# A change to a kernel

A Trainium2 kernel in raw Bass. Each change is traced through the code before it is run; then its result is given, and at the end why.

## The inputs

From the reference program:

~~~python
kernel_name = 'mk_xattn_ffn_d1_seqx_r2_d0a17a'
~~~

The reference program's inputs, by name, type and shape:

~~~text
x: float32 [4, 1024, 1024]
ctx_2048: float32 [4, 1024, 1024]
mask_Bx1xS2_ff0: float32 [4, 1, 1024]
L0_ffn_router_w: float32 [32, 1024]
L0_ffn_e_bias: float32 [32]
L0_ffn_W_gate: float32 [32, 1024, 512]
L0_ffn_W_up: float32 [32, 1024, 512]
L0_ffn_W_down: float32 [32, 512, 1024]
L0_ffn_shared_gate: float32 [1024, 1024]
L0_ffn_shared_up: float32 [1024, 1024]
L0_ffn_shared_down: float32 [1024, 1024]
~~~

## The kernel

This version passes the check below. Parts that the changes do not touch are left out, as marked.

~~~python
from contextlib import ExitStack
import numpy as np
import concourse.bass as bass
from concourse import mybir
ALU = mybir.AluOpType
ACT = mybir.ActivationFunctionType
AX = mybir.AxisListType
F32 = mybir.dt.float32
F16 = mybir.dt.float16
BF16 = mybir.dt.bfloat16
I32 = mybir.dt.int32
U32 = mybir.dt.uint32
P = 128
# ... lines 14 to 21 left out
X_SCALE = 2.0 ** 10
# ... lines 23 to 28 left out
def moe_kernel(nc, x, ctx_in, mask, router_t, e_bias, w_gate, w_up, w_down, sh_gate, sh_up, sh_down, out,
               xn_dram, slot_dram):
    T, D = x.shape
    E = router_t.shape[1]
    SI = sh_gate.shape[1]
    I = SI // 2
    TOPK, NGRP, TOPG = 4, 8, 3
    EPG = E // NGRP
    C = -(-(5 * T) // (4 * E))
    HC = C // 2
    TC = C - P
    TQ = P // TC
    TD = D // TQ
    G = 256
    NT = G // P
    GROUPS = T // G
    KD = D // P
    KS = SI // P
    KI = I // P
    BATCH_TILES = 8
    HALF = 512
    CH = 4
    XCHUNKS = T // (CH * P)
    CCHUNKS = XCHUNKS - 2
    COLS = 2 * E
    with ExitStack() as stack:
        def sb(name, shape, dt):
            return stack.enter_context(nc.sbuf_tensor(name, shape, dt))
        def sem(name):
            return stack.enter_context(nc.semaphore(name))
        W = sb("W", [P, 49152], F16)
        BIG = sb("BIG", [P, 24576], BF16)
        X = sb("X", [P, 2 * NT * D], F32)
        FR = sb("FR", [P, 4096], F32)
        XT = sb("XT", [P, 2 * KD * G], F16)
# ... lines 64 to 85 left out
        sc1 = sb("sc1", [P, 16], F32)
# ... lines 87 to 116 left out
        tab = sb("tab", [P, E, 2, 2], F32)
        tok = sb("tok", [P, E], F32)
        quarter = sb("quarter", [P, 1], F32)
        gidx = sb("gidx", [P, COLS], U32)
# ... lines 121 to 125 left out
        PS = [stack.enter_context(nc.psum_tensor(f"ps{i}", [P, 512], F32)) for i in range(8)]
        def wview(at, k, n):
            return W[:, at:at + k * n].rearrange("p (k n) -> p k n", k=k)
        SW = [[wview((2 * m + v) * 8192, 8, 1024) for v in range(2)] for m in range(3)]
        EW = [[[wview(b * 24576 + (2 * m + v) * 4096, KI if m == 2 else KD, D if m == 2 else I) for v in range(2)]
# ... lines 131 to 137 stand in the diff
        lift_x = XT[:, :].bitcast(F32)
        lift_ctx = [HH[:, :].bitcast(F32), W[:, 24576:28672].bitcast(F32)]
        ew_stage = [BIG[:, 4096 * m:4096 * (m + 1)].bitcast(F32) for m in range(6)]
        xbuf = [X[:, b * NT * D:(b + 1) * NT * D].rearrange("p (t d) -> p t d", t=NT) for b in range(2)]
        xn = [FR[:, j * D:(j + 1) * D] for j in range(NT)]
        xqT = FR[:, 2048:3072].bitcast(BF16).rearrange("p (k t) -> p k t", k=KD)
# ... lines 144 to 146 left out
        xT = [XT[:, v * KD * G:(v + 1) * KD * G].rearrange("p (k t) -> p k t", k=KD) for v in range(2)]
# ... lines 148 to 164 left out
        xn_quarters = xn_dram.rearrange("t (c d) -> (t c) d", c=TQ)
        peak_row = lg[0:1, 0:P]
        peak_in = [PS[n][0:1, 0:P] for n in range(2)]
        peak_out = [PS[n][:, P:P + 1] for n in range(2)]
        logit_ps = PS[2][:, 0:G]
        score_ps = PS[3][:, 0:NT * E]
        pos_ps = PS[5][:, 0:NT * E].rearrange("p (t e) -> p t e", t=NT)
        ld_small = sem("ld_small")
# ... lines 173 to 179 stand in the diff
        ld_ew = [sem(f"ld_ew{m}") for m in range(6)]
        ld_xg = [sem(f"ld_xg{b}") for b in range(2)]
        st_init = sem("st_init")
        st_xn = [sem(f"st_xn{j}") for j in range(NT)]
        st_out = [sem(f"st_out{b}") for b in range(2)]
        st_slot = sem("st_slot")
        st_y = [sem(f"st_y{b}") for b in range(2)]
        consts_ready = sem("consts_ready")
        pool_step = sem("pool_step")
        x_sum, x_mean, x_square, x_norm, p1_done = map(sem, ("x_sum", "x_mean", "x_square", "x_norm", "p1_done"))
        a_lift = sem("a_lift")
        amax_ready, x_root, peak_across, peak_spread, peak_back, scales_ready = map(
            sem, ("amax_ready", "x_root", "peak_across", "peak_spread", "peak_back", "scales_ready"))
        sw_hi, sw_lo, rw_hi, rw_lo = map(sem, ("sw_hi", "sw_lo", "rw_hi", "rw_lo"))
        pe_gu, pe_xq, pe_xa, pe_xt, pe_dn, pe_lg, pe_lt, pe_pos = map(
            sem, ("pe_gu", "pe_xq", "pe_xa", "pe_xt", "pe_dn", "pe_lg", "pe_lt", "pe_pos"))
        a_v, a_cv, a_xq, a_xn, a_xh, a_sig, a_hh, a_lg, a_sc = map(
            sem, ("a_v", "a_cv", "a_xq", "a_xn", "a_xh", "a_sig", "a_hh", "a_lg", "a_sc"))
        d_pos = sem("d_pos")
        d_q, d_cq, d_x2, d_var, d_nb, d_xl, d_t, d_h, d_hl, d_out, d_picks, d_route, d_chain = map(
            sem, ("d_q", "d_cq", "d_x2", "d_var", "d_nb", "d_xl", "d_t", "d_h", "d_hl", "d_out", "d_picks",
                  "d_route", "d_chain"))
        a_hi, d_lo, t_xq, t_xn = map(sem, ("a_hi", "d_lo", "t_xq", "t_xn"))
        p_xm, p_rs, p_carry = map(sem, ("p_xm", "p_rs", "p_carry"))
        x_gu, x_xt, x_dn, x_hi, x_lo, x_sig, x_hh, x_xh, x_y, x_t, x_h, x_hl, x_xl = map(
            sem, ("x_gu", "x_xt", "x_dn", "x_hi", "x_lo", "x_sig", "x_hh", "x_xh", "x_y", "x_t", "x_h",
                  "x_hl", "x_xl"))
        def wait(eng, s, value):
            if isinstance(value, int) and value <= 0:
                return
            eng.wait_ge(s, value)
# ... lines 211 to 214 left out
        class Chain:
            def __init__(self, eng, s):
                self.eng, self.s, self.before, self.n = eng, s, 0, 0
            def do(self, ins):
                ins.then_inc(self.s, 1)
                self.n += 1
            def sync(self):
                self.eng.wait_ge(self.s, self.before + self.n)
            def link(self, ins):
                self.do(ins)
                self.sync()
            def close(self):
# ... lines 227 to 233 stand in the diff
        PEAKS = [("b", 0), ("x", 0), ("x", 1), ("b", 1), ("x", 2), ("c", 0), ("x", 3), ("c", 1), ("x", 4), ("c", 2),
                 ("x", 5), ("c", 3), ("x", 6), ("c", 4), ("c", 5), ("x", 7), ("b", 2), ("b", 3)]
        RING = [piece for piece in LOADS if piece[0] != "b"]
        RING_PEAKS = [piece for piece in PEAKS if piece[0] != "b"]
        def p1_at(piece):
            return RING.index(piece) % 6
        def p1_loads(piece):
            n = RING.index(piece)
            return sum(q[0] == "c" or q[1] > 1 for q in RING[n % 6:n + 1:6])
# ... lines 243 to 251 stand in the diff
            return (PS[2 + s][:, :] if s < 2 else et_tail).rearrange("p (k t) -> p k t", k=4 if s < 2 else KD)
        def rows(dram, start, count):
            return dram[bass.ds(start, count), :]
        block = stack.enter_context(nc.Block())
        @block.sync
        def _(sp):
            def p1_load(piece):
# ... lines 259 to 263 left out
                if kind == "x" and c < 2:
                    for t in range(CH):
                        at = (c * CH + t) * P
                        sp.dma_start(p1_slot[n][:, t * D:(t + 1) * D], x[at:at + P, :]).then_inc(ld_first[c * CH + t], 16)
# ... lines 268 to 271 left out
                sp.dma_start(ctx0[m].rearrange("p (t d) -> p t d", t=2),
                             ctx_in[m * 256:(m + 1) * 256, :].rearrange("(t p) d -> p t d", p=P)).then_inc(ld_c0[m], 16)
            def sw_load(n):
# ... lines 275 to 284 stand in the diff
                             .rearrange("(k p) i -> p k i", p=P)).then_inc(ld_sw[s], 16)
            def x_load(f, b):
                sp.dma_start(xbuf[b], rows(x, f * G, G).rearrange("(t p) d -> p t d", p=P)).then_inc(ld_x[b], 16)
            def ctx_load(t, slot):
                sp.dma_start(ctx_ring[slot], rows(ctx_in, t * P, P)).then_inc(ld_ctx[slot], 16)
            for piece in LOADS:
                if piece[0] == "b":
# ... lines 292 to 294 left out
                if piece == ("x", 4):
                    sp.wait_ge(consts_ready, 2)
                    sp.dma_start(out[T:T + C, :].rearrange("(t p) d -> p t d", p=HC),
                                 zeros.rearrange("p (t d) -> p t d", t=2)).then_inc(st_init, 16)
                    sp.dma_start(slot_dram.rearrange("(e s) w -> e s w", e=E), slot_init).then_inc(st_init, 16)
                if piece == ("c", 5):
                    x_load(0, 0)
            x_load(1, 1)
# ... lines 303 to 309 stand in the diff
            def ew_load(e, m):
                src = rows((w_gate, w_up, w_down)[m // 2], (e * 2 + m % 2) * P, P)
                sp.dma_start(ew_stage[m], src).then_inc(ld_ew[m], 16)
            def xn_stores(f):
                for j in range(NT):
                    wait(sp, a_xn, 2 * f + j + 1)
                    sp.dma_start(rows(xn_dram, f * G + j * P, P), xn[j]).then_inc(st_xn[j], 16)
            def xq_transposes(f):
                for j in range(NT):
                    sp.dma_start_transpose(xqT[:, :, j * P:(j + 1) * P], xq[j]).then_inc(t_xq, 16)
            def xn_stores_and_transposes(f):
                for v, ready in ((0, a_hi), (1, d_lo)):
                    sp.wait_ge(ready, 2 * f)
                    sp.dma_start(rows(xn_dram, f * G + v * P, P), xn[v]).then_inc(st_xn[v], 16)
                    for j in range(NT):
                        sp.dma_start_transpose(xT[v][:, :, j * P:(j + 1) * P], (xh, xl)[v][j]).then_inc(t_xn, 16)
            def group(g, r, front=True, ctx=2):
                first = isinstance(g, int) and g == 0
                if first:
                    sp.wait_ge(d_cq, 8)
                elif front:
# ... lines 331 to 343 stand in the diff
                    sp.wait_ge(d_cq, 9)
                if ctx == 2:
# ... lines 346 to 352 stand in the diff
                    xn_stores_and_transposes(g + 1)
                for j in range(NT):
                    if not front:
# ... lines 356 to 358 left out
                    wait(sp, d_out, 4 * g + 2 * j + 2)
                    sp.dma_start(rows(out, g * G + j * P, P), xbuf[r][:, j, :]).then_inc(st_out[r], 16)
# ... lines 361 to 366 left out
            for g in range(10, GROUPS - 1):
                group(g, g % 2, ctx=max(12 - g, 0))
            sp.wait_ge(pe_xa, 4 * GROUPS)
            for m in range(6):
                if m == 5:
                    sp.wait_ge(t_xn, 64 * (GROUPS - 1))
                ew_load(0, m)
# ... lines 374 to 382 stand in the diff
                ew_load(1, m)
            with sp.Fori(2, E) as e:
                for m in range(6):
                    wait(sp, x_lo, e * 6 + (m - 5))
# ... lines 387 to 390 left out
        def _(pool):
# ... lines 392 to 419 left out
            for c in range(XCHUNKS):
                for h in range(2):
                    cols = slice(c * CH + 2 * h, c * CH + 2 * h + 2)
                    pool.wait_ge(x_sum, 2 * c + h + 1)
                    gp.tensor_scalar(xmean[:, cols], xsum[:, cols], -1.0 / D, None, ALU.mult).then_inc(x_mean, 1)
                cols = slice(c * CH, (c + 1) * CH)
# ... lines 426 to 448 left out
            def fill_slots(g, front):
                pool.wait_ge(d_route, g + 1)
                pool_carry(2 * g + (2 if front else 1))
                for m in range(NT * TOPK):
                    gp.indirect_dma_start(out=slot_dram[:, :],
                                          out_offset=bass.IndirectOffsetOnAxis(ap=dest[:, m:m + 1], axis=0),
                                          in_=payload[:, m, :], in_offset=None,
                                          bounds_check=E * C - 1, oob_is_err=False).then_inc(st_slot, 16)
# ... lines 457 to 468 left out
                group(pair * 2 + 1, 1)
            for g in range(10, GROUPS):
                group(g, g % 2, front=g < GROUPS - 1)
# ... lines 472 to 483 stand in the diff
                gp.tensor_copy(gix[:, 2 * b:2 * b + 2], gidx[:, cols(e)]).then_inc(pool_step, 1)
                pool.wait_ge(pool_step, step)
                pool_carry(carries)
                for dst, src, u in ((xg[b], xn_dram, 0), (xgt[b], xn_quarters, 1)):
                    gp.indirect_dma_start(out=dst, out_offset=None, in_=src[:, :],
                                          in_offset=bass.IndirectOffsetOnAxis(ap=gix[:, 2 * b + u:2 * b + u + 1], axis=0),
                                          bounds_check=src.shape[0] - 1, oob_is_err=False).then_inc(ld_xg[b], 16)
            def scatter(e, b, step, carries):
                gp.tensor_copy(six[:, 2 * b:2 * b + 2], sidx[:, cols(e)]).then_inc(pool_step, 1)
# ... lines 493 to 495 left out
                for src, dst, u in ((ybuf[b], out, 0), (ytail[b], out_quarters, 1)):
                    gp.indirect_dma_start(out=dst[:, :],
                                          out_offset=bass.IndirectOffsetOnAxis(ap=six[:, 2 * b + u:2 * b + u + 1], axis=0),
                                          in_=src, in_offset=None, bounds_check=(T + C) * (TQ if u else 1) - 1,
                                          oob_is_err=True, compute_op=ALU.add).then_inc(st_y[b], 16)
            for j in range(NT):
                pool.wait_ge(st_xn[j], 16 * GROUPS)
            pool.wait_ge(d_lo, 2 * (GROUPS - 1))
# ... lines 504 to 509 stand in the diff
            ch.do(gp.tensor_scalar(wts_cols[:, :, 0:2], tab[:, :, 0, 1].unsqueeze(2).to_broadcast([P, E, 2]), DOWN_PROJ, None,
                                   ALU.mult))
            ch.do(gp.tensor_scalar(wts_cols[:, :, 2], tab[:, :, 1, 1], DOWN_PROJ, None, ALU.mult))
            ch.sync()
            gather(1, 1, SLOT_STEPS + 2, 2 * GROUPS + 1)
            for b in range(2):
                pool.wait_ge(st_out[b], 16 * GROUPS)
            def expert(e, b, more=True):
# ... lines 518 to 528 left out
                else:
                    wait(pool, st_y[1], e * 16)
# ... lines 531 to 556 left out
        def _(act):
            ac = nc.scalar
            def split_hi(n):
# ... lines 560 to 565 left out
                m, k0, k, ih = SW_PIECES[n]
# ... lines 567 to 570 left out
            for c in range(XCHUNKS):
# ... lines 572 to 574 left out
                for t in range(CH):
                    if c < 2:
                        act.wait_ge(ld_first[c * CH + t], 16)
                    n, at = c * CH + t, slot[:, t * D:(t + 1) * D]
                    ins = ac.activation(at, at, ACT.Copy, accum_out=xsum[:, n:n + 1])
# ... lines 580 to 584 left out
                for t in range(CH):
                    if t % 2 == 0:
                        act.wait_ge(x_mean, 2 * c + t // 2 + 1)
                    n, at = c * CH + t, slot[:, t * D:(t + 1) * D]
                    ins = ac.activation(at, at, ACT.Square, bias=xmean[:, n:n + 1], accum_out=xsq[:, n:n + 1])
                    if t % 2:
                        ins.then_inc(x_square, 1)
            def x_scaled(f, b):
                settle(act)
                act.wait_ge(ld_x[b], 16 * (f // 2 + 1) if isinstance(f, int) else (f - b) * 8 + 16)
                for j in range(NT):
# ... lines 596 to 602 left out
                    ac.activation(xn[j], xbuf[b][:, j, :], ACT.Identity, bias=b1[:, bass.ds(n, 1)],
                                  scale=a1[:, bass.ds(n, 1)]).then_inc(a_v, 1)
            def ctx_scaled(view):
                ac.activation(view, view, ACT.Copy, scale=sc1[:, 6:7]).then_inc(a_cv, 1)
            def xq_evac(f):
                wait(act, pe_xa, 4 * f)
                for j in range(NT):
                    act.wait_ge(pe_xq, 2 * f + j + 1)
                    ac.activation(xqT[:, :, j * P:(j + 1) * P],
                                  PS[6 + j][:, :].bitcast(BF16).rearrange("p (k t) -> p k t", k=KD),
                                  ACT.Copy).then_inc(a_xq, 1)
# ... lines 614 to 618 left out
            def xn_hi(f):
                for j in range(NT):
                    act.wait_ge(a_xn, 2 * f + j + 1)
                    ac.activation(xh[j], xn[j], ACT.Copy, scale=X_SCALE).then_inc(a_hi, 1)
            def xt_hi(f):
                for j in range(NT):
# ... lines 625 to 631 stand in the diff
                    act.wait_ge(d_cq, 2 * m - 2)
                ctx_scaled(ctx0[m])
                act.wait_ge(a_cv, m + 1)
                ac.activation(lift_ctx[m % 2], ctx0[m], ACT.Copy, scale=LIFT).then_inc(a_lift, 1)
# ... lines 636 to 638 left out
            for j in range(NT):
                act.wait_ge(a_v, j + 1)
                ac.activation(lift_x[:, j * D:(j + 1) * D], xn[j], ACT.Copy, scale=LIFT).then_inc(a_lift, 1)
# ... lines 642 to 651 left out
            def ring_scaled(slot, count):
                act.wait_ge(ld_ctx[slot], count)
                ctx_scaled(ctx_ring[slot])
            def group(g, r, front=True, ctx=2, weights=None):
# ... lines 656 to 662 stand in the diff
                    ac.activation(sig[ic % 2], PS[ic % 2][:, 0:G], ACT.Sigmoid, scale=UP_PROJ).then_inc(a_sig, 1)
                    act.wait_ge(d_h, 8 * g + ic + 1)
                    if ic == 0:
                        wait(act, pe_dn, 4 * g)
                    ac.activation(hT[0][:, ic, :], h32[ic % 2], ACT.Copy).then_inc(a_hh, 1)
                    if ic == 0:
                        act.wait_ge(pe_lg, g + 1)
                        ac.activation(lg[:, :], logit_ps, ACT.Copy, scale=UP_PROJ).then_inc(a_lg, 1)
                    if ic == 1:
                        act.wait_ge(pe_lt, g + 1)
                        wait(act, d_route, g)
                        ac.activation(s_sb[:, :, :], score_ps.rearrange("p (t e) -> p t e", t=NT),
# ... lines 675 to 680 stand in the diff
                        ring_scaled(0, 16)
                if ctx == 2 and not first:
                    ring_scaled(0, 16 * g + 32)
# ... lines 684 to 696 stand in the diff
            with act.Fori(1, 5) as pair:
                group(pair * 2, 0)
                group(pair * 2 + 1, 1)
            for g in range(10, GROUPS - 1):
                group(g, g % 2, ctx=max(12 - g, 0))
            def ew_hi(e, b, m, first=False):
                act.wait_ge(ld_ew[m], e * 16 + 16)
                if first and m == 0:
                    act.wait_ge(pe_gu, 8 * GROUPS)
                if not first:
                    wait(act, x_gu if m < 4 else x_dn, e * 4 - 4 if m < 4 else e * 3 - 3)
# ... lines 708 to 714 left out
                ac.activation(dst, stage, ACT.Copy, scale=W_SCALE).then_inc(x_hi, 1)
            def et_hi(e):
                for s in range(3):
                    act.wait_ge(x_xt, e * 3 + (s + 1))
                    ac.activation(et_part(eT[0], s), et_bank(s), ACT.Copy, scale=X_SCALE).then_inc(x_xh, 1)
# ... lines 720 to 763 left out
        def _(dve):
# ... lines 765 to 767 left out
            def abs_max(view, col):
                ins = ve.tensor_reduce(amax[:, col:col + 1], view, AX.X, ALU.max, apply_absolute_value=True)
                return ins
            def x_peak(c):
                slot = p1_slot[p1_at(("x", c))]
                for h in range(2):
                    dve.wait_ge(x_square, 2 * c + h + 1)
                    ins = ve.tensor_reduce(xpeak[:, c * CH + 2 * h:c * CH + 2 * h + 2],
# ... lines 776 to 789 left out
            def fp8_scale(n):
                at = 4 * n
# ... lines 792 to 807 left out
            def x_round(f, j, scratch):
                dve.wait_ge(a_v, 2 * f + j + 1)
                if isinstance(f, int) and f == 1:
                    dve.wait_ge(pe_xq, 2)
                else:
                    dve.wait_ge(t_xn, 64 * f - 64)
                wait(dve, d_q, 2 * f + j)
                fp8_round(xn[j], scratch, xq[j]).then_inc(d_q, 1)
# ... lines 816 to 843 left out
            def ctx0_round(m, tiles=2):
                dve.wait_ge(a_lift, 3 + m)
                for t in range(0, 2, tiles):
                    cols = slice(t * D, (t + tiles) * D)
                    fp8_round_lifted(ctx0[m][:, cols], lift_ctx[m % 2][:, cols],
                                     BIG[:, (2 * m + t) * D:(2 * m + t + tiles) * D]).then_inc(d_cq, tiles)
            fp8_scale(1)
            ve.tensor_tensor(sc1[:, 9:10], sc1[:, 3:4], sc1[:, 7:8], ALU.mult).then_inc(scales_ready, 1)
# ... lines 852 to 855 left out
            def split_lo(n):
                s, stage = sw_slot(n)
                m, k0, k, ih = SW_PIECES[n]
                dve.wait_ge(sw_hi, n + 1)
                cut = (slice(None), slice(k0, k0 + k), slice(ih * 512, (ih + 1) * 512))
                ve.scalar_tensor_tensor(out=SW[m][1][cut], in0=stage.rearrange("p (k i) -> p k i", k=k),
                                        scalar=W_SCALE, in1=SW[m][0][cut], op0=ALU.mult,
                                        op1=ALU.subtract).then_inc(sw_lo, 1)
            def add_cross(f, b, j):
                dve.wait_ge(p_xm, 16 * f + 16)
# ... lines 866 to 873 stand in the diff
                for h in range(2):
                    ch.do(ve.bn_stats(st2[:, j, h, :], xbuf[b][:, j, h * HALF:(h + 1) * HALF]))
                ch.sync()
                carry(ve, 1)
                ch.link(ve.bn_aggr(mv2[:, j, :], st2[:, j, :, :]))
                ve.tensor_scalar(ve2[:, j:j + 1], mv2[:, j, 1:2], LN_EPS, None, ALU.add).then_inc(d_var, 1)
            def shift(f, j):
                dve.wait_ge(p_rs, 2 * f + j + 1)
                ve.scalar_tensor_tensor(out=nb2[:, j:j + 1], in0=mv2[:, j, 0:1], scalar=-1.0, in1=rs2[:, j:j + 1],
                                        op0=ALU.mult, op1=ALU.mult).then_inc(d_nb, 1)
            def xn_lo(f, j):
# ... lines 885 to 899 stand in the diff
            ln2_stats(0, 0, 0)
            add_cross(0, 0, 1)
# ... lines 902 to 912 stand in the diff
                ch.link(ve.tensor_tensor(sc[:, :, :], s_sb[:, :, :], bias_sb[:, :].unsqueeze(1).to_broadcast([P, NT, E]),
                                         ALU.add))
                q = sc[:, :, :].rearrange("p t (g i) -> p (t g) i", i=EPG)
                ch.do(ve.tensor_tensor(g_a[:, :], q[:, :, 0], q[:, :, 1], ALU.max))
                ch.do(ve.tensor_tensor(g_b[:, :], q[:, :, 2], q[:, :, 3], ALU.max))
                ch.do(ve.tensor_tensor(g_c[:, :], q[:, :, 0], q[:, :, 1], ALU.add))
                ch.do(ve.tensor_tensor(g_d[:, :], q[:, :, 2], q[:, :, 3], ALU.add))
# ... lines 920 to 976 left out
            def route_slots(g):
# ... lines 978 to 984 left out
                wait(dve, st_slot, g * (16 * NT * TOPK))
# ... lines 986 to 995 left out
                ve.tensor_copy(sc1[:, 10:11], sc1[:, 9:10]).then_inc(d_route, 1)
            def add_shared(g, r, u):
                j, h = u // 2, u % 2
                at = xbuf[r][:, j, h * HALF:(h + 1) * HALF]
                dve.wait_ge(pe_dn, 4 * g + u + 1)
                ve.scalar_tensor_tensor(out=at, in0=PS[4 + u % 2][:, :], scalar=DOWN_PROJ, in1=at, op0=ALU.mult,
                                        op1=ALU.add).then_inc(d_out, 1)
            def ctx_round(g, t, slot, tiles):
                dve.wait_ge(a_cv, tiles - 4)
                wait(dve, pe_xa, 4 * g + 4)
                fp8_round(ctx_ring[slot], M_main, BIG[:, bass.ds((t & 15) * D, D)]).then_inc(d_cq, 1)
# ... lines 1007 to 1015 stand in the diff
                    ve.scalar_tensor_tensor(out=gup, in0=bank[:, G:2 * G], scalar=H_SCALE * UP_PROJ * UP_PROJ,
                                            in1=sig[ic % 2], op0=ALU.mult, op1=ALU.mult).then_inc(d_t, 1)
# ... lines 1018 to 1033 stand in the diff
                        read_positions(g)
                        route_slots(g)
                    dve.wait_ge(a_hh, n + 1)
                    ve.tensor_tensor(hT[1][:, ic, :], h32[ic % 2], hT[0][:, ic, :], ALU.subtract).then_inc(d_hl, 1)
# ... lines 1038 to 1049 stand in the diff
                    route_slots(g)
                if weights:
                    weights(0)
                add_shared(g, r, 0)
                if front:
                    xn_lo(g + 1, 0)
                    xn_lo(g + 1, 1)
                if ctx == 2:
                    if first:
                        ctx_round(0, 8, 0, 10)
                    else:
                        ctx_round(g, 2 * g + 10, 0, 2 * g + 11)
                if weights:
                    weights(1)
                add_shared(g, r, 1)
# ... lines 1065 to 1080 stand in the diff
            group(1, 1)
            ch.close()
            base = ch.before - 2 * STEPS
            with dve.Fori(1, 5) as pair:
                for r in range(2):
                    ch.before, ch.n = pair * (2 * STEPS) + (base + r * STEPS), 0
# ... lines 1087 to 1089 left out
            def ew_lo(e, b, m):
# ... lines 1091 to 1094 left out
                cut = (slice(None), slice((m % 2) * k, (m % 2) * k + k), slice(None))
# ... lines 1096 to 1109 left out
            def expert(e, b, more=True):
                for ic in range(KI):
                    bank = PS[ic % 2]
# ... lines 1113 to 1135 left out
        def _(pe):
            te = nc.tensor
            def product(out_ps, weights, data, chunks, cols, pieces=None):
                (whi, wlo), (xhi, xlo) = weights, data
                steps = [(a, b, k) for k in range(chunks) for a, b in ((whi, xhi), (whi, xlo), (wlo, xhi))]
                for n, (a, b, k) in enumerate(steps):
                    if pieces is not None and n in (0, len(steps) // 2):
                        pe.wait_ge(sw_lo, pieces + 1 + (n > 0))
                    ins = te.matmul(out_ps, a[:, k, cols], b[:, k, :], start=n == 0, stop=n == len(steps) - 1)
                return ins
            def down(out_ps, acts, weights, chunks, toks, cols, last_chunk=None, between=None):
                (hhi, hlo), (whi, wlo) = acts, weights
                steps = [(a, b, k) for k in range(chunks) for a, b in ((hhi, whi), (hhi, wlo), (hlo, whi))]
                for n, (a, b, k) in enumerate(steps):
# ... lines 1150 to 1153 left out
                    ins = te.matmul(out_ps, a[:, k, toks], b[:, k, cols], start=n == 0, stop=n == len(steps) - 1)
                return ins
            def xq_transpose(f):
                wait(pe, d_xl, 4 * f)
                for j in range(NT):
                    pe.wait_ge(d_q, 2 * f + j + 1)
                    bank = PS[6 + j][:, :].bitcast(BF16)
                    for k in range(KD):
                        ins = te.transpose(bank[:, k * P:(k + 1) * P], xq[j][:, k * P:(k + 1) * P], identb[:, :])
                    ins.then_inc(pe_xq, 1)
            def cross(f):
                batch = f >> 2
                pe.wait_ge(d_cq, batch * 8 + 8)
                wait(pe, a_lg, f)
                wait(pe, a_sc, f)
# ... lines 1169 to 1179 stand in the diff
                pe.wait_ge(a_xq, 2)
                for k in range(KD):
                    if k % 2 == 0 or k == KD - 1:
# ... lines 1183 to 1189 stand in the diff
                                ins.then_inc(pe_xa, 1)
            def xt_transpose(f, j):
                pe.wait_ge(a_xn, 2 * f + j + 1)
                for h in range(2):
# ... lines 1194 to 1202 stand in the diff
                pe.wait_ge(ld_xg[b], (e - b) * 16 + 32)
                for s in range(2):
                    for k in range(4):
                        ins = te.transpose(PS[2 + s][:, k * P:(k + 1) * P], xg[b][:, (4 * s + k) * P:(4 * s + k + 1) * P],
                                           identf[:, :])
                    ins.then_inc(x_xt, 1)
                quarters = et_tail.rearrange("p (c q t) -> p q c t", c=TQ, q=2)
                for q in range(2):
                    ins = te.transpose(quarters[:, q], xgt[b][:, q * P:(q + 1) * P], identf[:, :])
                ins.then_inc(x_xt, 1)
            def first_rows():
# ... lines 1214 to 1230 stand in the diff
                            for v in range(2):
                                ins = te.matmul(logit_ps[2 * E * v:2 * E * (v + 1), :], rw[:, k, :], xT[v][:, k, :],
                                                start=k == 0, stop=k == KD - 1)
                        ins.then_inc(pe_lg, 1)
                    if ic == 1:
                        pe.wait_ge(a_lg, g + 1)
                        for j in range(NT):
                            ins = te.matmul(score_ps[:, j * E:(j + 1) * E], lg[:, j * P:(j + 1) * P], sel[:, :],
                                            start=True, stop=True)
                        ins.then_inc(pe_lt, 1)
                    if ic == (KS - 1 if front else 3):
                        pe.wait_ge(d_picks, g + 1)
                        wait(pe, d_out, 4 * g)
                        wait(pe, d_route, g)
# ... lines 1245 to 1248 left out
                        te.matmul(pos_ps[:, 1, :], ones[:, :], cumb[:, :], start=False, stop=True).then_inc(pe_pos, 1)
# ... lines 1250 to 1283 left out
            def expert(e, b, more=True):
                pe.wait_ge(x_lo, e * 6 + 4)
                pe.wait_ge(x_xl, e * 3 + 3)
                for ic in range(KI):
                    wait(pe, x_h, e * 4 + (ic - 1 if ic > 1 else 0))
                    cols = slice(ic * P, (ic + 1) * P)
# ... lines 1290 to 1298 left out
                def main_rows(h, ks):
                    for k in ks:
                        for n, (a, w) in enumerate(passes):
                            ins = te.matmul(PS[4 + h][:, :], a[:, k, 0:P], w[:, k, h * HALF:(h + 1) * HALF],
                                            start=k == 0 and n == 0, stop=k == KI - 1 and n == 2)
                    return ins
                def tail_rows():
                    for k in range(KI):
                        for n, (a, w) in enumerate(passes):
                            for c in range(TQ):
                                ins = te.matmul(dn_tail[c * TC:(c + 1) * TC, :], a[:, k, P:C],
# ... lines 1310 to 1333 left out
def kernel(**inputs):
# ... lines 1335 to 1337 left out
    T, D = 4096, 1024
    def pieces(w):
        e, rows, cols = w.shape
        return w.reshape(e, 2, rows // 256, 128, cols).transpose(0, 1, 3, 2, 4).reshape(e * 256, rows // 256 * cols)
    data = {
# ... lines 1343 to 1362 left out
    args.append(nc.dram_tensor("slots", (32 * 160, 2), F32).ap())
# ... lines 1364 to 1366 left out
~~~

## The check

Each version is built for the chip and then run in the instruction-level simulator with its race detector on. The run must end, and the outputs must be finite and agree with the reference within bounds. A version can fail by a data race, a semaphore race, a deadlock, NaN or inf, wrong values, a read of memory that it has not written, or a refusal by the build. The simulator fills memory that was never written with NaN and refuses most reads of bytes that still belong to an earlier tile.

## Change 1, to the kernel above

~~~diff
--- before.py
+++ after.py
@@ -131,7 +131,7 @@
                for m in range(3)] for b in range(2)]
         p1_slot = [W[:, s * 8192:(s + 1) * 8192].bitcast(F32) for s in range(6)]
         sw_stage = [W[:, 32768 + 4096 * s:32768 + 4096 * (s + 1)].bitcast(F32) for s in range(4)]
-        sd_stage = [BIG[:, 10240 + 2048 * s:10240 + 2048 * (s + 1)].bitcast(F32) for s in range(3)]
+        sd_stage = [BIG[:, at:at + 2048].bitcast(F32) for at in (10240, 12288, 14336, 20480)]
         ctx0 = [BIG[:, 8192 + 4096 * m:8192 + 4096 * (m + 1)].bitcast(F32) for m in range(4)]
         ctx_ring = [BIG[:, 16384 + 2048 * s:16384 + 2048 * (s + 1)].bitcast(F32) for s in range(2)]
         M_main = BIG[:, 22528:24576].bitcast(F32)
@@ -173,7 +173,7 @@
         ld_first = [sem(f"ld_first{t}") for t in range(2 * CH)]
         ld_p1 = [sem(f"ld_p1_{s}") for s in range(6)]
         ld_c0 = [sem(f"ld_c0_{m}") for m in range(4)]
-        ld_sw = [sem(f"ld_sw{s}") for s in range(7)]
+        ld_sw = [sem(f"ld_sw{s}") for s in range(8)]
         ld_x = [sem(f"ld_x{b}") for b in range(2)]
         ld_ctx = [sem(f"ld_ctx{b}") for b in range(2)]
         ld_tab = sem("ld_tab")
@@ -227,7 +227,8 @@
                 self.before, self.n = self.before + self.n, 0
         SW_PIECES = [(m, k, 4, ih) for ih in range(2) for m in range(2) for k in (0, 4)]
         SW_PIECES += [(2, k, 2, nh) for nh in range(2) for k in (0, 2, 4, 6)]
-        FIRST_SPLITS = [(4, 5), (6,), (7,), (8,), (9,), (10,), (11, 12), (13, 14), (15,)]
+        FIRST_HI = [(4, 5), (6,), (7,), (8, 9), (10,), (11,), (), (), (12, 13, 14, 15)]
+        FIRST_LO = [(4,), (5,), (6, 7), (), (), (), (), (8, 9, 10, 11), (12, 13), (14, 15)]
         sw_dram = [sh_gate, sh_up, sh_down]
         LOADS = [("x", 0), ("b", 0), ("x", 1), ("x", 2), ("b", 1), ("x", 3), ("c", 0), ("x", 4), ("c", 1), ("x", 5),
                  ("c", 2), ("x", 6), ("c", 3), ("x", 7), ("c", 4), ("c", 5), ("b", 2), ("b", 3)]
@@ -243,9 +244,14 @@
         def p1_freed(piece):
             return RING_PEAKS.index(piece) + 1
         def sw_slot(n):
-            return (n % 4, sw_stage[n % 4]) if n < 8 else (4 + (n - 8) % 3, sd_stage[(n - 8) % 3])
+            return (n % 4, sw_stage[n % 4]) if n < 8 else (4 + n % 4, sd_stage[n % 4])
         def sw_uses(n):
-            return n // 4 + 1 if n < 8 else (n - 8) // 3 + 1
+            return n // 4 + 1 if n < 8 else (n - 8) // 4 + 1
+        def xt_bank(j, h):
+            return PS[(2 if j else 6) + h][:, :]
+        def cross_bank(f, j, h):
+            first = isinstance(f, int) and f == 0
+            return PS[(2, 4 if first else 6)[j] + h][:, :]
         def et_part(view, s):
             return view[:, 4 * s:4 * s + 4, 0:P] if s < 2 else view[:, :, P:C]
         def et_bank(s):
@@ -275,10 +281,10 @@
                 s, stage = sw_slot(n)
                 if n < 8:
                     wait(sp, sw_lo, n - 3)
-                elif n < 11:
-                    wait(sp, d_cq, n - 6)
+                elif n < 12:
+                    wait(sp, d_cq, n - 6 if n < 11 else 7)
                 else:
-                    wait(sp, sw_lo, n - 2)
+                    wait(sp, sw_lo, n - 3)
                 m, k0, k, ih = SW_PIECES[n]
                 sp.dma_start(stage.rearrange("p (k i) -> p k i", k=k),
                              sw_dram[m][k0 * P:(k0 + k) * P, ih * 512:(ih + 1) * 512]
@@ -303,7 +309,7 @@
             sp.wait_ge(p1_done, max(p1_freed(piece) for piece in RING if p1_at(piece) > 3))
             for n in range(4):
                 sw_load(n)
-            for n in range(4, 11):
+            for n in range(4, 12):
                 sw_load(n)
             ctx_load(9, 1)
             ctx_load(8, 0)
@@ -331,13 +337,14 @@
                     wait(sp, st_out[1 - r], (g + r) * 16)
                     x_load(g + 1, 1 - r)
                 if first:
-                    sw_load(11)
-                    sw_load(12)
                     sp.wait_ge(d_q, 4)
                     xq_transposes(1)
-                    for n in range(13, 16):
+                    for n in range(12, 16):
                         sw_load(n)
                     xn_stores_and_transposes(1)
+                if isinstance(g, int) and g == 1:
+                    sp.wait_ge(d_cq, 10)
+                    ctx_load(11, 1)
                 if front and not first:
                     sp.wait_ge(d_q, 2 * g + 4)
                 elif first:
@@ -346,7 +353,7 @@
                     ctx_load(2 * g + 10, 0)
                 if front and not first:
                     xq_transposes(g + 1)
-                if ctx == 2:
+                if ctx == 2 and not first:
                     wait(sp, d_cq, 2 * g + 10)
                     ctx_load(2 * g + 11, 1)
                 if front and not first:
@@ -374,9 +381,10 @@
             sp.wait_ge(st_slot, 16 * NT * TOPK * GROUPS)
             with nc.allow_non_contiguous_dma(reason="the slot table is read once"):
                 slots = slot_dram.rearrange("(e s) w -> s e w", e=E)
-                sp.dma_start(tab[:, :, 0, :], slots[0:P]).then_inc(ld_tab, 16)
-                for c in range(TQ):
-                    sp.dma_start(tab[c * TC:(c + 1) * TC, :, 1, :], slots[P:C]).then_inc(ld_tab, 16)
+                for cut in (slice(0, 2), slice(2, E)):
+                    sp.dma_start(tab[:, cut, 0, :], slots[0:P, cut]).then_inc(ld_tab, 16)
+                    for c in range(TQ):
+                        sp.dma_start(tab[c * TC:(c + 1) * TC, cut, 1, :], slots[P:C, cut]).then_inc(ld_tab, 16)
             group(GROUPS - 1, 1, front=False, ctx=0)
             for m in (4, 5):
                 sp.wait_ge(x_lo, m + 1)
@@ -472,12 +480,14 @@
             pool.wait_ge(ld_tab, 16 * (1 + TQ))
             tail = lambda view: view.rearrange("p (e u) -> p e u", u=2)[:, :, 1]
             main = lambda view: view.rearrange("p (e u) -> p e u", u=2)[:, :, 0]
-            ch.link(gp.tensor_scalar(tok[:, :], tab[:, :, 1, 0], float(T - 1), None, ALU.min))
-            ch.do(gp.tensor_scalar(main(gidx[:, :]), tab[:, :, 0, 0], float(T - 1), None, ALU.min))
-            ch.do(gp.tensor_scalar(tail(gidx[:, :]), tok[:, :], float(TQ), quarter[:, 0:1], ALU.mult, ALU.add))
-            ch.sync()
+            def gather_indices(cut):
+                ch.link(gp.tensor_scalar(tok[:, cut], tab[:, cut, 1, 0], float(T - 1), None, ALU.min))
+                ch.do(gp.tensor_scalar(main(gidx[:, :])[:, cut], tab[:, cut, 0, 0], float(T - 1), None, ALU.min))
+                ch.do(gp.tensor_scalar(tail(gidx[:, :])[:, cut], tok[:, cut], float(TQ), quarter[:, 0:1], ALU.mult, ALU.add))
+                ch.sync()
+            gather_indices(slice(0, 2))
             ch.close()
-            GATHER_STEPS, SLOT_STEPS = ch.before, ch.before + 4
+            GATHER_STEPS, SLOT_STEPS = ch.before, ch.before + 7
             def cols(e):
                 return bass.ds(e * 2, 2)
             def gather(e, b, step, carries):
@@ -504,6 +514,8 @@
             pool.wait_ge(t_xn, 64 * (GROUPS - 1))
             gather(0, 0, GATHER_STEPS + 1, 2 * GROUPS)
             ch.before += 1
+            pool.wait_ge(ld_tab, 32 * (1 + TQ))
+            gather_indices(slice(2, E))
             ch.do(gp.tensor_copy(main(sidx[:, :]), tab[:, :, 0, 0]))
             ch.do(gp.tensor_scalar(tail(sidx[:, :]), tab[:, :, 1, 0], float(TQ), quarter[:, 0:1], ALU.mult, ALU.add))
             wts_cols = wts[:, :].rearrange("p (e u) -> p e u", u=3)
@@ -625,7 +637,7 @@
                     for h in range(2):
                         act.wait_ge(pe_xt, 4 * f + 2 * j + h + 1)
                         ac.activation(xT[0][:, 4 * h:4 * h + 4, j * P:(j + 1) * P],
-                                      PS[6 + h][:, :].rearrange("p (k t) -> p k t", k=4), ACT.Copy,
+                                      xt_bank(j, h).rearrange("p (k t) -> p k t", k=4), ACT.Copy,
                                       scale=X_SCALE).then_inc(a_xh, 1)
             def ctx0_scaled(m):
                 if m > 1:
@@ -656,7 +668,7 @@
                 first = isinstance(g, int) and g == 0
                 for ic in range(KS):
                     if first:
-                        for n in FIRST_SPLITS[ic]:
+                        for n in FIRST_HI[ic]:
                             split_hi(n)
                     act.wait_ge(pe_gu, 8 * g + ic + 1)
                     wait(act, d_t, 8 * g + (ic - 1 if ic > 1 else 0))
@@ -675,6 +687,8 @@
                                       ACT.Sigmoid).then_inc(a_sc, 1)
                         if front:
                             x_scaled(g + 1, 1 - r)
+                        if isinstance(g, int) and g == 1:
+                            ring_scaled(0, 32)
                     if ctx and ic == 3:
                         ring_scaled(1, 16 * g + 16)
                     if first and ic == 5:
@@ -684,13 +698,11 @@
                 if weights:
                     weights()
                 if first:
-                    for n in FIRST_SPLITS[KS]:
+                    for n in FIRST_HI[KS]:
                         split_hi(n)
                 if front:
                     ln2(g + 1, 1 - r)
                     xn_hi(g + 1)
-                if first:
-                    ring_scaled(0, 32)
             act.wait_ge(rw_lo, 1)
             group(0, 0)
             group(1, 1)
@@ -866,8 +878,7 @@
                 for h in range(2):
                     at = xbuf[b][:, j, h * HALF:(h + 1) * HALF]
                     dve.wait_ge(pe_xa, 4 * f + 2 * j + h + 1)
-                    bank = PS[4 + h] if j and isinstance(f, int) and f == 0 else PS[2 + h]
-                    ve.scalar_tensor_tensor(out=at, in0=bank[:, :], scalar=sc1[:, 9:10], in1=at,
+                    ve.scalar_tensor_tensor(out=at, in0=cross_bank(f, j, h), scalar=sc1[:, 9:10], in1=at,
                                             op0=ALU.mult, op1=ALU.add).then_inc(d_x2, 1)
             def ln2_stats(f, b, j):
                 dve.wait_ge(d_x2, 4 * f + 2 * j + 2)
@@ -885,15 +896,11 @@
                 dve.wait_ge(a_hi, 2 * f + (j - 1))
                 ve.scalar_tensor_tensor(out=xl[j], in0=xn[j], scalar=X_SCALE, in1=xh[j], op0=ALU.mult,
                                         op1=ALU.subtract).then_inc(d_lo, 1)
-            def residual(f, b):
-                for j in range(NT):
-                    add_cross(f, b, j)
-                    ln2_stats(f, b, j)
             def xt_lo(f, j):
                 for h in range(2):
                     dve.wait_ge(a_xh, 4 * f + 2 * j + h + 1)
                     ve.scalar_tensor_tensor(out=xT[1][:, 4 * h:4 * h + 4, j * P:(j + 1) * P],
-                                            in0=PS[6 + h][:, :].rearrange("p (k t) -> p k t", k=4), scalar=X_SCALE,
+                                            in0=xt_bank(j, h).rearrange("p (k t) -> p k t", k=4), scalar=X_SCALE,
                                             in1=xT[0][:, 4 * h:4 * h + 4, j * P:(j + 1) * P],
                                             op0=ALU.mult, op1=ALU.subtract).then_inc(d_xl, 1)
             add_cross(0, 0, 0)
@@ -902,11 +909,9 @@
             shift(0, 0)
             ln2_stats(0, 0, 1)
             shift(0, 1)
-            split_lo(0)
-            split_lo(1)
             xt_lo(0, 0)
             xt_lo(0, 1)
-            for n in range(2, 4):
+            for n in range(4):
                 split_lo(n)
             def route_groups(g):
                 dve.wait_ge(a_sc, g + 1)
@@ -1007,9 +1012,6 @@
             def group(g, r, front=True, ctx=2, weights=None):
                 first = isinstance(g, int) and g == 0
                 for ic in range(KS):
-                    if first:
-                        for n in FIRST_SPLITS[ic]:
-                            split_lo(n)
                     n = 8 * g + ic
                     bank = PS[ic % 2]
                     dve.wait_ge(a_sig, n + 1)
@@ -1018,16 +1020,21 @@
                     dve.wait_ge(d_t, n + 1)
                     wait(dve, a_hh, 8 * g + (ic - 1 if ic > 1 else 0))
                     ve.tensor_tensor(h32[ic % 2], gup, bank[:, 0:G], ALU.mult).then_inc(d_h, 1)
-                    if ic == 1:
+                    if first:
+                        for piece in FIRST_LO[ic]:
+                            split_lo(piece)
+                    if isinstance(g, int) and g == 1 and ic in (0, 2):
+                        ctx_round(1, 9 + ic // 2, 1 - ic // 2, 10 + ic // 2)
+                    if ic - first == 1:
                         route_groups(g)
-                    if ic == 2:
+                    if ic - first == 2:
                         route_experts()
-                    if ic == (5 if front else 2):
+                    if ic - first == (5 if front else 2):
                         route_picks()
-                    if ic == (5 if front else 3):
+                    if ic - first == (5 if front else 3):
                         route_weights()
-                    if front and ic in (3, 4):
-                        x_round(g + 1, ic - 3, M_main)
+                    if front and ic - first in (3, 4):
+                        x_round(g + 1, ic - first - 3, M_main)
                     if ctx and ic == 6 and not first:
                         ctx_round(g, 2 * g + 9, 1, 2 * g + 10)
                     if ic == 4 and not front:
@@ -1038,12 +1045,14 @@
                 if first:
                     read_positions(0)
                 if front:
-                    residual(g + 1, 1 - r)
+                    for j in range(NT):
+                        add_cross(g + 1, 1 - r, j)
+                        if first:
+                            for piece in FIRST_LO[KS + j]:
+                                split_lo(piece)
+                        ln2_stats(g + 1, 1 - r, j)
                     for j in range(NT):
                         shift(g + 1, j)
-                if first:
-                    for n in FIRST_SPLITS[KS]:
-                        split_lo(n)
                 if front and not first:
                     read_positions(g)
                 if front:
@@ -1065,16 +1074,10 @@
                 if weights:
                     weights(2)
                 add_shared(g, r, 2)
-                if first:
-                    dve.wait_ge(d_cq, 9)
-                    ctx_round(0, 9, 1, 10)
                 if weights:
                     weights(3)
                     et_lo(0)
                 add_shared(g, r, 3)
-                if first:
-                    dve.wait_ge(d_cq, 10)
-                    ctx_round(0, 10, 0, 11)
             ch.close()
             STEPS = GROUP_STEPS
             group(0, 0)
@@ -1169,11 +1172,9 @@
                 pe.wait_ge(t_xq, 32 * f)
                 for j in range(NT):
                     for h in range(2):
-                        if j:
-                            pe.wait_ge(d_x2, 4 * f + h + 1)
                         for k in range(KD):
                             ctx_at = (batch & 1) * (8 * D) + (k * D + h * HALF)
-                            ins = te.matmul(PS[2 + h][:, :], xqT[:, k, j * P:(j + 1) * P], BIG[:, bass.ds(ctx_at, HALF)],
+                            ins = te.matmul(cross_bank(f, j, h), xqT[:, k, j * P:(j + 1) * P], BIG[:, bass.ds(ctx_at, HALF)],
                                             start=k == 0, stop=k == KD - 1)
                         ins.then_inc(pe_xa, 1)
             def cross_first():
@@ -1183,7 +1184,7 @@
                         pe.wait_ge(d_cq, k + 2 if k < KD - 2 else k + 1)
                     for j in range(NT):
                         for h in range(2):
-                            ins = te.matmul(PS[2 + 2 * j + h][:, :], xqT[:, k, j * P:(j + 1) * P],
+                            ins = te.matmul(cross_bank(0, j, h), xqT[:, k, j * P:(j + 1) * P],
                                             BIG[:, k * D + h * HALF:k * D + (h + 1) * HALF],
                                             start=k == 0, stop=k == KD - 1)
                             if k == KD - 1:
@@ -1194,9 +1195,9 @@
                     if j == 0:
                         pe.wait_ge(a_xq, 2 * f + h + 1)
                     else:
-                        pe.wait_ge(d_xl, 4 * f + h + 1)
+                        pe.wait_ge(d_x2, h + 1)
                     for k in range(4):
-                        ins = te.transpose(PS[6 + h][:, k * P:(k + 1) * P], xn[j][:, (4 * h + k) * P:(4 * h + k + 1) * P],
+                        ins = te.transpose(xt_bank(j, h)[:, k * P:(k + 1) * P], xn[j][:, (4 * h + k) * P:(4 * h + k + 1) * P],
                                            identf[:, :])
                     ins.then_inc(pe_xt, 1)
             def et_transpose(e, b):
@@ -1214,17 +1215,44 @@
                 pe.wait_ge(a_lg, GROUPS)
                 pe.wait_ge(d_route, GROUPS)
                 et_transpose(0, 0)
+            def first_products():
+                xhi, xlo = xT
+                pe.wait_ge(sw_hi, 2)
+                for j in range(NT):
+                    pe.wait_ge(d_xl, 2 * j + 2)
+                    toks = slice(j * P, (j + 1) * P)
+                    for ic in range(2):
+                        for k in range(KD):
+                            for n, data in enumerate((xhi, xlo)):
+                                te.matmul(PS[ic][:, toks], SW[0][0][:, k, ic * P:(ic + 1) * P], data[:, k, toks],
+                                          start=j == 0 and k == 0 and n == 0, stop=False)
+                pe.wait_ge(sw_hi, 4)
+                for ic in range(2):
+                    for k in range(KD):
+                        for n, data in enumerate((xhi, xlo)):
+                            te.matmul(PS[ic][:, G:2 * G], SW[1][0][:, k, ic * P:(ic + 1) * P], data[:, k, :],
+                                      start=False, stop=False)
+                for piece in range(4):
+                    m, k0, count, _ = SW_PIECES[piece]
+                    pe.wait_ge(sw_lo, piece + 1)
+                    for ic in range(2):
+                        for k in range(k0, k0 + count):
+                            ins = te.matmul(PS[ic][:, m * G:(m + 1) * G], SW[m][1][:, k, ic * P:(ic + 1) * P],
+                                            xhi[:, k, :], start=False, stop=m == 1 and k == KD - 1)
+                        if piece == 3:
+                            ins.then_inc(pe_gu, 1)
             def group(g, r, front=True):
                 if isinstance(g, int) and g == 0:
-                    pe.wait_ge(d_xl, 4)
+                    first_products()
                 else:
                     pe.wait_ge(t_xn, 64 * g)
                 for ic in range(KS):
                     first = isinstance(g, int) and g == 0 and ic % 4 == 0
                     wait(pe, d_h, 8 * g + (ic - 1 if ic > 1 else 0))
                     cols = slice(ic * P, (ic + 1) * P)
-                    product(PS[ic % 2][:, 0:G], SW[0], xT, KD, cols, ic if first else None)
-                    product(PS[ic % 2][:, G:2 * G], SW[1], xT, KD, cols, ic + 2 if first else None).then_inc(pe_gu, 1)
+                    if not (isinstance(g, int) and g == 0 and ic < 2):
+                        product(PS[ic % 2][:, 0:G], SW[0], xT, KD, cols, ic if first else None)
+                        product(PS[ic % 2][:, G:2 * G], SW[1], xT, KD, cols, ic + 2 if first else None).then_inc(pe_gu, 1)
                     if ic == 0:
                         pe.wait_ge(d_x2, 4 * g + 4)
                         for k in range(KD):
~~~

### Trace

1. The diff, in order.
 - `sd_stage`: four stages, the new one at BIG 20480:22528; `ld_sw` grows to 8.
 - `FIRST_SPLITS` becomes `FIRST_HI` and `FIRST_LO`; `sw_slot` and `sw_uses` go modulo 4.
 - `xt_bank` uses PS6/7 for j=0 and PS2/3 for j=1. `cross_bank` uses PS2/3 for j=0, and PS4/5 (f=0) or PS6/7 for j=1.
 - `sw_load`: thresholds on `d_cq` and `sw_lo`; pieces 4..11 are loaded early, 12..15 in group 0.
 - `ctx_load(11, 1)` moves to group 1.
 - The `tab` reads are cut into columns 0:2 and 2:E, all on `ld_tab`.
 - Pool: `gather_indices` runs in two parts, with waits 16*(1+TQ) and 32*(1+TQ); SLOT_STEPS +7.
 - ACT: bank names, hi splits, tile 10 scaled in group 1.
 - DVE: lo splits moved, tiles 9 and 10 rounded in group 1, routing of group 0 one chunk later, splits inside the residual.
 - PE: `d_x2` wait dropped in `cross`, changed wait in `xt_transpose`, new `first_products`.

2. Stage memory. `ctx0[3]` covers BIG 20480:24576; its first tile is tile 6, at 20480:22528. Does load 11 overwrite live data? It waits `d_cq` 7, the rounding of tiles 0..6. Loads 8, 9 and 10 wait 2, 3 and 4 and land at 10240, 12288 and 14336, over tiles 1, 2 and 3. Load 12 reuses the stage of 8 and waits `sw_lo` 9, which is `split_lo(8)`; load 15 waits 12. `M_main` starts at 22528, outside the new stage. The memory is free each time.

3. Do the splits deadlock? Loads 4..7 wait `sw_lo` 1..4, and DVE does `split_lo(0..3)` before group 0. PE at ic=4 waits up to `sw_lo` 8; `FIRST_LO` completes pieces 6 and 7 at ic=2. Pieces 8..11 get hi by ic=5 and lo at ic=7. SP reaches load 12 after `d_q` 4 (DVE ic=5) and has issued `xq_transposes(1)` before it. Pieces 12..15 get hi after the ACT loop, lo around `add_cross(1, ...)`, which needs PE's `cross(1)` and `t_xq` 32, already issued by SP. No cycle is seen in the printed lines.

4. Context tiles. Scaling order gives `a_cv` 5 (tile 9), 6 (tile 8), then 7 (tile 10, group 1 ic=1) and 8 (tile 11, ic=3). `ctx_round(1, 9, 1, 10)` waits 6 and `ctx_round(1, 10, 0, 11)` waits 7. `d_cq` goes 9, 10, 11. SP in group 1 waits `d_cq` 10 before load 11 (slot 1 read), then loads tile 12 after 11. Tile 10 lands at BIG 10240:11264, over stage 0; `split_lo(12)` finished in group 0. The removed `d_cq` waits protected `M_main`; at ic=0 and ic=2 DVE first waits on its own `d_t`, incremented by a later instruction than the previous use of the scratch. Closed.

5. PSUM banks. `xt_transpose` j=1 writes PS2/3, read by `add_cross(0,0,0)`; `pe.wait_ge(d_x2, h + 1)` covers each half. Group 0 logits then write PS2 after `first_products` waited `d_xl` 4, so both ACT and DVE have read the transposes. In `cross(f)`, PS2/3 is guarded by `a_lg` and `a_sc`, and PS6/7 was last read in `add_cross(f-1, ..., 1)`, behind the `d_x2` 4g+4 wait at ic=0 of the preceding group. For f=1 it was last read before `d_xl` 4. The dropped wait guarded a bank that j=1 no longer shares.

6. `first_products` accumulation. Only j=0, k=0, n=0 has `start=True`. As the Trainium skill's PSUM page states, that flag clears the bits of the whole 2 KiB bank, so the first write to columns 128:256 and 256:512 overwrites, later ones add. The lo weights follow after `sw_lo` 1..4. Each ic increments `pe_gu` once, at piece 3, giving 2; the products for ic<2 are skipped. The sum has the same three terms.

7. Pool steps. Let GATHER_STEPS be s. Gather 0 makes s+1, the second `gather_indices` adds 3 (s+4), four slot instructions give s+8, gather 1 gives s+9. SLOT_STEPS+2 is s+7+2 = s+9. The counts agree. Gathers 0 and 1 read columns 0:2 and 2:4 of `gidx`, which the first and both parts wrote in time.

8. `ld_tab`. T=4096, E=32: C=160, TC=32, TQ=4. The loop `for cut in (slice(0, 2), slice(2, E))` issues 1+4 DMAs per cut, ten in all, each `.then_inc(ld_tab, 16)`, with no wait between the cuts. The full total is 160. Pool's first wait is `pool.wait_ge(ld_tab, 16 * (1 + TQ))`, i.e. 80. Before the change 80 was the full total; now it is half. Can the second cut's DMAs supply part of the 80?

9. The Trainium skill's DMA page says completion is not FIFO per issuing engine and that two in-flight DMAs sharing a semaphore can let an earlier threshold pass before the earlier DMA has landed. Here, for example, early engine completions of cut 1's DMAs can fill the count to 80, while the fifth of cut 0 is still writing `tab[96:128, 0:2, 1, :]`. Pool then reads `tab[:, cut, 1, 0]` at once. The SP queue has no barrier, and nothing Pool waits on lies between the two cuts. The later wait of 160 comes after `tok` and `gidx` for experts 0 and 1 were computed, so it closes only the second half.

10. Weighing. Weight staging, banks, tile order and Pool counts close. The wait for 80 on `ld_tab` is open: ten unordered increments can meet it. It can also expose a stale read of `tab`, but the immediate fault is that different increments can meet the wait, present in the program structure whatever the timing. The forecast is a semaphore race on `ld_tab`.

Verdict before the run: it fails with a semaphore race (chance of passing: 7 in 100).

### Result

The version failed with a semaphore race.

~~~text
SemaphoreRace: Pool (I-1034) waits for semaphore $131 ld_tab >= 80, which can be met by SP (I-408) (incremented it to 16), SP (I-409) (incremented it to 32), SP (I-410) (incremented it to 48), SP (I-411) (incremented it to 64), SP (I-412) (incremented it to 80) and also by SP (I-413) (incremented it to 96), SP (I-414) (incremented it to 112), SP (I-415) (incremented it to 128), SP (I-416) (incremented it to 144), SP (I-417) (incremented it to 160): on hardware the wait may pass after either.
~~~

## Trying a fix

Steps 8 to 10 found this fault. Pool (I-1034) is the wait for 80 on `ld_tab`. SP (I-408) to SP (I-412) are the five DMAs of cut 0:2, and SP (I-413) to SP (I-417) those of cut 2:E, which need a semaphore of their own.

~~~diff
--- before.py
+++ after.py
@@ -178,4 +178,5 @@
         ld_ctx = [sem(f"ld_ctx{b}") for b in range(2)]
         ld_tab = sem("ld_tab")
+        ld_tab_rest = sem("ld_tab_rest")
         ld_ew = [sem(f"ld_ew{m}") for m in range(6)]
         ld_xg = [sem(f"ld_xg{b}") for b in range(2)]
@@ -382,8 +383,8 @@
             with nc.allow_non_contiguous_dma(reason="the slot table is read once"):
                 slots = slot_dram.rearrange("(e s) w -> s e w", e=E)
-                for cut in (slice(0, 2), slice(2, E)):
-                    sp.dma_start(tab[:, cut, 0, :], slots[0:P, cut]).then_inc(ld_tab, 16)
+                for cut, landed in ((slice(0, 2), ld_tab), (slice(2, E), ld_tab_rest)):
+                    sp.dma_start(tab[:, cut, 0, :], slots[0:P, cut]).then_inc(landed, 16)
                     for c in range(TQ):
-                        sp.dma_start(tab[c * TC:(c + 1) * TC, cut, 1, :], slots[P:C, cut]).then_inc(ld_tab, 16)
+                        sp.dma_start(tab[c * TC:(c + 1) * TC, cut, 1, :], slots[P:C, cut]).then_inc(landed, 16)
             group(GROUPS - 1, 1, front=False, ctx=0)
             for m in (4, 5):
@@ -515,5 +516,5 @@
             gather(0, 0, GATHER_STEPS + 1, 2 * GROUPS)
             ch.before += 1
-            pool.wait_ge(ld_tab, 32 * (1 + TQ))
+            pool.wait_ge(ld_tab_rest, 16 * (1 + TQ))
             gather_indices(slice(2, E))
             ch.do(gp.tensor_copy(main(sidx[:, :]), tab[:, :, 0, 0]))
~~~

Each cut now has five increments of 16 on its own semaphore, and each Pool wait asks for the full 80, so no other DMA can supply part of either count. Pool's step counts stay as they were. One more semaphore is allocated. The remaining risk is a second fault in the large change that the first one hid, or a left-out use of `ld_tab`; both seem small. Chance of passing: 86 in 100.

The patched version passed the check.

The run confirms that the program passes with the second cut on `ld_tab_rest`; the left-out lines therefore hold no use of `ld_tab` that fails the check. The patched version was not run on a chip. The patch cures the fault: each wait for 80 now asks for the full total of its own semaphore. It adds no wait, keeps the early start on experts 0 and 1, and costs one more semaphore.

## Why change 1 failed

The deciding rule is in the Trainium skill's DMA page: completion is not FIFO per issuing engine, and DMAs in flight on one semaphore can fill an earlier count. When a wait counts DMAs' increments, increments that it did not count are safe only when ordered after the wait or after the counted increments; here neither holds. Before the change, 80 was the full total, so no other DMA could help meet the wait. By that page a chip could be harmed too: stale `tab` values would become wrong gather indices.

The trace in hindsight. The forecast was right, by the real cause. Steps 8 and 9 decided it.

Step 7 has one false clause: gathers 0 and 1 read columns "which the first and both parts wrote". `gather_indices(slice(0, 2))` covers experts 0 and 1, so it alone writes `gidx` columns 0:4; the second part writes 4:64. Step 9 uses the right extent. The step counts s+4, s+8 and s+9 hold.

Step 4's scratch argument rests on the left-out body of `fp8_round`. The patched version keeps the staging, bank and Pool-count changes, and it passed, so the check settles those doubts in the simulator.

To carry over. When a batch of DMAs on one semaphore is split so that a consumer may start after the first part, check whether its wait is still the full total issued by then; if later DMAs on that semaphore can be in flight and are ordered neither after the wait nor after the counted increments, the partial count does not identify the first part.
